# A change to a kernel

A Trainium2 kernel in Tile for eight cores. Each change is traced through the code before it is run; then its result is given, and at the end why.

## The inputs

From the reference program:

~~~python
kernel_name = 'mk_perceiver_d1_seqx_r2_09b28c'
~~~

The reference program's inputs, by name, type and shape, before any split over the cores:

~~~text
x: bfloat16 [8, 128, 512]
ctx_1024: bfloat16 [8, 2048, 512]
L0_xattn_Wq: bfloat16 [512, 512]
L0_xattn_Wk: bfloat16 [512, 512]
L0_xattn_Wv: bfloat16 [512, 512]
L0_xattn_Wo: bfloat16 [512, 512]
L0_xattn_bo: bfloat16 [512]
L0_attn_wq: bfloat16 [512, 1024]
L0_attn_wk_down: bfloat16 [512, 64]
L0_attn_wv_down: bfloat16 [512, 64]
L0_attn_wk_up: bfloat16 [32, 128]
L0_attn_wv_up: bfloat16 [32, 128]
L0_attn_wo: bfloat16 [1024, 512]
L0_ffn_Wg: bfloat16 [512, 8]
L0_ffn_Wu: bfloat16 [8, 512, 1024]
L0_ffn_Wd: bfloat16 [8, 1024, 512]
L0_ffn_W1: bfloat16 [512, 1024]
L0_ffn_W2: bfloat16 [1024, 512]
~~~

## The kernel

This version passes the check below.

~~~python
from concourse import mybir
import concourse.bass as bass
from concourse import masks
from concourse.libnrt import PhysicalAddress
from concourse.replica_groups import get_dma_mask_from_physical, logical_to_physical_core_id
AF = mybir.ActivationFunctionType
ALU = mybir.AluOpType
AX = mybir.AxisListType
BF = mybir.dt.bfloat16
F32 = mybir.dt.float32
RANK = ("core_a", "core_b", "hbm")
def input_shard_spec():
    return {"x": (RANK, None, None), "ctx_1024": (RANK, None, None)}
def kernel(tc, ins, outs):
    nc = tc.nc
    out = outs[0]
    from contextlib import ExitStack
    with ExitStack() as es:
        cst = es.enter_context(tc.tile_pool(name="cst", bufs=1))
        wts = es.enter_context(tc.tile_pool(name="wts", bufs=1))
        wk = es.enter_context(tc.tile_pool(name="wk", bufs=2))
        pp = es.enter_context(tc.psum_pool(name="pp", bufs=1))
        class Banks:
            def __init__(self, ids):
                self.ids, self.i = ids, 0
            def tile(self, shape, dt, name=None):
                b = self.ids[self.i % len(self.ids)]
                self.i += 1
                return pp.tile(shape, dt, name=f"bank{b}")
        pm, ps = Banks([0, 1]), Banks([2, 3, 4, 5])
        x_bf = cst.tile([128, 512], BF, name="x_bf")
        def wload(name, key, k, n, eng=nc.sync, src=None):
            t = wts.tile([128, k, n], BF, name=name)
            s = ins[key][:, :] if src is None else src
            eng.dma_start(out=t[:], in_=s.rearrange("(k p) n -> p k n", p=128))
            return t
        exp_ = es.enter_context(tc.tile_pool(name="exp_", bufs=10))
        big = tc.tile_pool(name="big", bufs=1)
        bigp = big.__enter__()
        ctx = ins["ctx_1024"]
        ctxT = [None] * 4
        def load_ctx(c, parts=1):
            ctxT[c] = bigp.tile([128, 4, 512], BF, name="ctxT", bufs=4)
            w = 512 // parts
            for i in range(parts):
                nc.sync.dma_start_transpose(out=ctxT[c][:, :, i * w:(i + 1) * w],
                                            in_=ctx[0, c * 512 + i * w:c * 512 + (i + 1) * w, :])
        def wbig(name, key, eng, parts=1):
            t = bigp.tile([128, 4, 512], BF, name=name)
            w = 512 // parts
            for i in range(parts):
                eng.dma_start(out=t[:, :, i * w:(i + 1) * w],
                              in_=ins[key][:, i * w:(i + 1) * w].rearrange("(k p) n -> p k n", p=128))
            return t
        wk_t = wbig("wk_t", "L0_xattn_Wk", nc.scalar, 2)
        load_ctx(0, 2)
        nc.sync.dma_start(out=x_bf[:], in_=ins["x"].rearrange("o n d -> (o n) d"))
        wv_t = wbig("wv_t", "L0_xattn_Wv", nc.sync)
        wq_t = wbig("wq_t", "L0_xattn_Wq", nc.sync)
        for c in range(1, 4):
            load_ctx(c)
        seq = [("L0_ffn_W1", None, 4), ("L0_ffn_W2", None, 8)]
        for e in range(8):
            seq += [("L0_ffn_Wu", e, 4), ("L0_ffn_Wd", e, 8)]
        ffw = []
        def load_ffn(pool, tag, cnt):
            for _ in range(cnt):
                key, e, k = seq[len(ffw)]
                t = pool.tile([128, k, 4096 // k], BF, name=tag)
                src = ins[key][:, :] if e is None else ins[key][e]
                nc.sync.dma_start(out=t[:], in_=src.rearrange("(k p) n -> p k n", p=128))
                ffw.append(t)
        wo_t = wload("wo_t", "L0_xattn_Wo", 4, 512)
        bo_t = cst.tile([128, 512], BF, name="bo_t")
        nc.gpsimd.memset(bo_t[:], 0.0)
        sel0 = cst.tile([128, 128], BF, name="sel0")
        nc.gpsimd.memset(sel0[:], 0.0)
        nc.gpsimd.memset(sel0[0:1, :], 1.0)
        nc.sync.dma_start(out=bo_t[0:1, :], in_=ins["L0_xattn_bo"].rearrange("(o d) -> o d", o=1))
        awq_t = wload("awq_t", "L0_attn_wq", 4, 1024)
        dn_t = wts.tile([128, 4, 128], BF, name="dn_t")
        nc.sync.dma_start(out=dn_t[:, :, 0:64], in_=ins["L0_attn_wk_down"].rearrange("(k p) n -> p k n", p=128))
        nc.sync.dma_start(out=dn_t[:, :, 64:128], in_=ins["L0_attn_wv_down"].rearrange("(k p) n -> p k n", p=128))
        kup = wts.tile([128, 2, 128], BF, name="kup")
        vup = wts.tile([128, 2, 128], BF, name="vup")
        nc.gpsimd.memset(kup[:], 0.0)
        nc.gpsimd.memset(vup[:], 0.0)
        for g in range(2):
            nc.sync.dma_start(out=kup[g * 32:(g + 1) * 32, g, :], in_=ins["L0_attn_wk_up"][:, :])
            nc.sync.dma_start(out=vup[64 + g * 32:64 + (g + 1) * 32, g, :], in_=ins["L0_attn_wv_up"][:, :])
        awo_t = wload("awo_t", "L0_attn_wo", 8, 512)
        wg_t = wload("wg_t", "L0_ffn_Wg", 4, 8)
        load_ffn(exp_, "fw", 10)
        ident = cst.tile([128, 128], BF, name="ident")
        masks.make_identity(nc, ident[:])
        cmask = cst.tile([128, 4, 128], BF, name="cmask")
        nc.gpsimd.memset(cmask[:], 0.0)
        nc.gpsimd.affine_select(out=cmask[:], in_=cmask[:], pattern=[[0, 4], [1, 128]],
                                compare_op=ALU.is_ge, fill=-1e30, base=0, channel_multiplier=-1)
        nc.scalar.preload_act_table_set("natural_log_exp_and_others")
        zw = cst.tile([128, 512], BF, name="zw")
        nc.vector.memset(zw[:], 0.0)
        eps = cst.tile([128, 1], F32, name="eps")
        nc.vector.memset(eps[:], 1e-5)
        ones = cst.tile([128, 128], BF, name="ones")
        nc.vector.memset(ones[:], 1.0)
        iota = cst.tile([128, 256], F32, name="iota")
        nc.gpsimd.iota(iota[:], pattern=[[1, 256]], base=0, channel_multiplier=0,
                       allow_small_or_imprecise_dtypes=True)
        tri = cst.tile([128, 128], BF, name="tri")
        nc.gpsimd.memset(tri[:], 1.0)
        nc.gpsimd.affine_select(out=tri[:], in_=tri[:], pattern=[[1, 128]],
                                compare_op=ALU.is_gt, fill=0.0, base=0, channel_multiplier=-1)
        wz = pm.tile([128, 512], F32, name="mm")
        def warm(dst, rhs, n=1):
            for _ in range(n):
                nc.tensor.matmul(dst, zw[:, 0:128], rhs, start=True, stop=True, skip_group_check=True)
        warm(wz[:], zw[:], 8)
        def stats(srcs):
            st = wk.tile([128, 2, 6], F32, name="ln_st")
            for i, sr_ in enumerate(srcs):
                nc.vector.bn_stats(st[:, i, :], sr_)
            mv = wk.tile([128, 2], F32, name="ln_mv")
            nc.vector.bn_aggr(mv[:], st[:, 0:len(srcs), :].rearrange("p a b -> p (a b)"))
            lv = wk.tile([128, 1], F32, name="ln_lv")
            nc.scalar.activation(lv[:], mv[:, 1:2], AF.Ln, bias=eps[:])
            rs = wk.tile([128, 1], F32, name="ln_rs")
            nc.scalar.activation(rs[:], lv[:], AF.Exp, scale=-0.5)
            return mv, rs
        def norm_t(srcs, name):
            mv, rs = stats(srcs)
            xc = cst.tile([128, 512], BF, name=name + "c")
            nmean = wk.tile([128, 1], F32, name="nmean")
            nc.vector.tensor_scalar_mul(nmean[:], mv[:, 0:1], -1.0)
            nc.vector.tensor_scalar(out=xc[:, 0:256], in0=srcs[0], scalar1=mv[:, 0:1], scalar2=None, op0=ALU.subtract)
            nc.scalar.activation(xc[:, 256:512], srcs[1], AF.Identity, bias=nmean[:])
            dg = wk.tile([128, 128], BF, name="dg")
            nc.vector.tensor_scalar(out=dg[:], in0=ident[:], scalar1=rs[:], scalar2=None, op0=ALU.mult)
            o = cst.tile([128, 4, 128], BF, name=name + "T")
            for i in range(2):
                t = pm.tile([128, 2, 128], F32, name="mm")
                for j in range(2):
                    k = i * 2 + j
                    nc.tensor.matmul(t[:, j, :], xc[:, k * 128:(k + 1) * 128], dg[:], start=True, stop=True)
                if i == 0:
                    nc.scalar.copy(o[:, 0:2, :], t[:])
                else:
                    nc.vector.tensor_copy(o[:, 2:4, :], t[:])
            return xc, rs, o
        qT = cst.tile([128, 4, 128], BF, name="qT")
        mv0, rs0 = stats([x_bf[:]])
        xln = cst.tile([128, 512], BF, name="xln")
        nc.vector.tensor_scalar(out=xln[:], in0=x_bf[:], scalar1=mv0[:, 0:1], scalar2=rs0[:],
                                op0=ALU.subtract, op1=ALU.mult)
        xlnT = cst.tile([128, 4, 128], BF, name="xlnT")
        def xtrans():
            t = pm.tile([128, 4, 128], BF, name="mm")
            for k in range(4):
                nc.tensor.transpose(t[:, k, :], xln[:, k * 128:(k + 1) * 128], ident[:])
            nc.scalar.copy(xlnT[:], t[:])
        def qproj():
            for i in range(2):
                qp = ps.tile([128, 2, 128], F32, name="sp")
                for jj in range(2):
                    j = i * 2 + jj
                    for k in range(4):
                        nc.tensor.matmul(qp[:, jj, :], wq_t[:, k, j * 128:(j + 1) * 128], xlnT[:, k, :],
                                         start=(k == 0), stop=(k == 3))
                if i == 0:
                    nc.vector.tensor_copy(qT[:, 0:2, :], qp[:])
                else:
                    nc.scalar.copy(qT[:, 2:4, :], qp[:])
        oacc = [pp.tile([128, 4, 65], F32, name=f"bank{6 + i}") for i in range(2)]
        KTs, vas, pts = {}, {}, {}
        def kproj(c, js, parts=1):
            if c not in KTs:
                KTs[c] = bigp.tile([128, 4, 512], BF, name="KT", bufs=2)
            w = 512 // parts
            kps = [(pm if c else ps).tile([128, 512], F32, name="mm") for j in js]
            for i in range(parts):
                for j, kp in zip(js, kps):
                    for k in range(4):
                        nc.tensor.matmul(kp[:, i * w:(i + 1) * w], wk_t[:, k, j * 128:(j + 1) * 128],
                                         ctxT[c][:, k, i * w:(i + 1) * w], start=(k == 0), stop=(k == 3))
            for j, kp in zip(js, kps):
                if c == 0 and j in (1, 2):
                    nc.scalar.copy(KTs[c][:, j, :], kp[:])
                else:
                    nc.vector.tensor_copy(KTs[c][:, j, :], kp[:])
        def vproj(m):
            c, u = divmod(m, 4)
            if u == 0:
                vas[c] = bigp.tile([128, 4, 8, 65], BF, name="va", bufs=2)
                nc.gpsimd.memset(vas[c][:, :, :, 64:65], 1.0)
            vp = pm.tile([128, 8, 64], F32, name="mm")
            for k in range(4):
                nc.tensor.matmul(vp[:], ctxT[c][:, k, u * 128:(u + 1) * 128], wv_t[:, k, :],
                                 start=(k == 0), stop=(k == 3))
            if m in (0, 4):
                nc.scalar.copy(vas[c][:, u, :, 0:64], vp[:])
            else:
                nc.vector.tensor_copy(vas[c][:, u, :, 0:64], vp[:])
        def scores(ms):
            for m in ms:
                pts[m] = wk.tile([128, 2, 4, 128], BF, name="pt", bufs=4)
            sps = {m: [ps.tile([128, 4, 128], F32, name="sp") for _ in range(2)] for m in ms}
            for m in ms:
                c, u = divmod(m, 4)
                for j in range(4):
                    for par in range(2):
                        r = slice(par * 64, par * 64 + 64)
                        nc.tensor.matmul(sps[m][par][:, j, :], KTs[c][r, j, u * 128:(u + 1) * 128], qT[r, j, :],
                                         start=True, stop=True)
            for m in ms:
                for par in range(2):
                    nc.scalar.activation(pts[m][:, par], sps[m][par][:], AF.Exp, scale=0.125)
        def pv(m):
            c, u = divmod(m, 4)
            for h in range(8):
                nc.tensor.matmul(oacc[h // 4][:, h % 4, :], pts[m][:, h % 2, h // 2, :], vas[c][:, u, h, :],
                                 start=(m == 0 and h % 4 == 0), stop=(m == 15), skip_group_check=True)
        ET = mybir.EngineType
        region = tc.manual_schedule(engines={ET.PE})
        region.__enter__()
        kproj(0, [0, 1], 2)
        kproj(0, [2])
        kproj(0, [3])
        xtrans()
        vproj(0)
        vproj(1)
        qproj()
        vproj(2)
        vproj(3)
        K, V = (lambda c, j: lambda: kproj(c, [j])), (lambda m: lambda: vproj(m))
        work = [[K(1, 0), K(1, 1)], [K(1, 2), K(1, 3), V(4)],
                [V(5), K(2, 0), K(2, 1)], [V(6), K(2, 2), K(2, 3), V(7)],
                [V(8), K(3, 0), K(3, 1), V(9)], [V(10), K(3, 2), K(3, 3), V(11)],
                [V(12), V(13), V(14)], [V(15)]]
        for p in range(8):
            scores([2 * p, 2 * p + 1])
            for i, item in enumerate(work[p]):
                item()
                left = len(work[p]) - 1 - i
                if 0 < p < 7 and left < 2:
                    pv(2 * p - 1 - left)
            if p == 7:
                pv(12)
                pv(13)
        res = []
        for i in range(2):
            res.append(pp.tile([128, 256], F32, name=f"bank{i}"))
            nc.tensor.matmul(res[i][:], ident[:], x_bf[:, i * 256:i * 256 + 256], start=True, stop=False,
                             skip_group_check=True)
            nc.tensor.matmul(res[i][:], sel0[:], bo_t[:, i * 256:i * 256 + 256], start=False, stop=False,
                             skip_group_check=True)
            if i == 0:
                pv(14)
                pv(15)
        pm, ps = Banks([2, 3]), Banks([4, 5, 6, 7])
        big.__exit__(None, None, None)
        late_cm = tc.tile_pool(name="late", bufs=5, reuse_waits="tile")
        late = late_cm.__enter__()
        load_ffn(late, "fl", 5)
        region.__exit__(None, None, None)
        region = tc.manual_schedule(engines={ET.PE, ET.DVE, ET.Activation})
        region.__enter__()
        rs = wk.tile([128, 8, 1], F32, name="rs")
        on = cst.tile([128, 8, 64], BF, name="on")
        for i in range(2):
            hs = slice(i * 4, i * 4 + 4)
            nc.vector.reciprocal(rs[:, hs, :], oacc[i][:, :, 64:65])
            nc.vector.tensor_tensor(out=on[:, hs, :], in0=oacc[i][:, :, 0:64],
                                    in1=rs[:, hs, :].broadcast_to([128, 4, 64]), op=ALU.mult)
        H = [slice(0, 256), slice(256, 512)]
        onf = on[:].rearrange("p h d -> p (h d)")
        wz = pm.tile([128, 512], F32, name="mm")
        warm(wz[:], zw[:], 2)
        oT = cst.tile([128, 4, 128], BF, name="oT")
        for i in range(2):
            t = ps.tile([128, 2, 128], BF, name="sp")
            for j in range(2):
                k = i * 2 + j
                nc.tensor.transpose(t[:, j, :], onf[:, k * 128:(k + 1) * 128], ident[:])
            if i == 0:
                nc.scalar.copy(oT[:, 0:2, :], t[:])
            else:
                nc.vector.tensor_copy(oT[:, 2:4, :], t[:])
        for kk in range(2):
            for i in range(2):
                for k in (2 * kk, 2 * kk + 1):
                    nc.tensor.matmul(res[i][:], oT[:, k, :], wo_t[:, k, H[i]], start=False, stop=(k == 3),
                                     skip_group_check=True)
        wz = pm.tile([128, 512], F32, name="mm")
        warm(wz[:], oT[:].rearrange("p a b -> p (a b)"), 5)
        spm = []
        for g in range(2):
            sp = ps.tile([128, 4, 128], F32, name="sp")
            nc.tensor.matmul(sp[:], ident[:], cmask[:], start=True, stop=False, skip_group_check=True)
            spm.append(sp)
        _, _, x1T = norm_t([r[:] for r in res], "x1")
        lat = pm.tile([128, 128], F32, name="mm")
        for k in range(4):
            nc.tensor.matmul(lat[:], dn_t[:, k, :], x1T[:, k, :], start=(k == 0), stop=(k == 3))
        latT = cst.tile([128, 128], BF, name="latT")
        nc.vector.tensor_copy(latT[:], lat[:])
        q2 = cst.tile([128, 8, 128], BF, name="q2")
        kvs = cst.tile([128, 4, 128], BF, name="kvs")
        def q2mm(dst, h):
            for k in range(4):
                nc.tensor.matmul(dst, awq_t[:, k, h * 128:(h + 1) * 128], x1T[:, k, :], start=(k == 0), stop=(k == 3))
        p2s = []
        def scores2(g):
            for i in range(g + 1):
                w = 4 // (g + 1)
                ws = slice(i * w, i * w + w)
                nc.tensor.matmul(spm[g][:, ws, :], kvs[:, g, :], q2[:, g * 4 + i * w:g * 4 + i * w + w, :],
                                 start=False, stop=True, skip_group_check=True)
            p2 = wk.tile([128, 4, 128], BF, name="p2")
            nc.scalar.activation(p2[:], spm[g][:], AF.Exp, scale=float(128 ** -0.5))
            p2s.append(p2)
        qq = [ps.tile([128, 4, 128], F32, name="sp") for _ in range(2)]
        for h in range(4):
            q2mm(qq[0][:, h, :], h)
        nc.scalar.copy(q2[:, 0:4, :], qq[0][:])
        kk = pm.tile([128, 2, 128], F32, name="mm")
        for g2 in range(2):
            nc.tensor.matmul(kk[:, g2, :], kup[:, g2, :], latT[:], start=True, stop=True)
        nc.vector.tensor_copy(kvs[:, 0:2, :], kk[:])
        vv = pm.tile([128, 2, 128], F32, name="mm")
        nc.tensor.matmul(vv[:], latT[:], vup[:], start=True, stop=True)
        nc.vector.tensor_copy(kvs[:, 2:4, :], vv[:])
        qb = pm.tile([128, 2, 128], F32, name="mm")
        for h in range(4, 6):
            q2mm(qq[1][:, h - 4, :], h)
        nc.scalar.copy(q2[:, 4:6, :], qq[1][:, 0:2, :])
        for h in range(6, 8):
            q2mm(qb[:, h - 6, :], h)
        nc.vector.tensor_copy(q2[:, 6:8, :], qb[:])
        scores2(0)
        wz = pm.tile([128, 512], F32, name="mm")
        warm(wz[:], q2[:, 0:4, :], 1)
        scores2(1)
        yn = cst.tile([128, 8, 128], BF, name="yn")
        yT = cst.tile([128, 8, 128], BF, name="yT")
        r2 = cst.tile([128, 8, 1], F32, name="r2")
        def pv2(g):
            p2 = p2s[g]
            hs = slice(g * 4, g * 4 + 4)
            sm = pm.tile([128, 4, 1], F32, name="mm")
            for hh in range(4):
                nc.tensor.matmul(sm[:, hh, :], p2[:, hh, :], ones[:, 0:1], start=True, stop=True)
            nc.vector.reciprocal(r2[:, hs, :], sm[:])
            yps2 = []
            for i in range(2):
                yp = ps.tile([128, 2, 128], F32, name="sp")
                h0 = g * 4 + i * 2
                for j in range(2):
                    nc.tensor.matmul(yp[:, j, :], p2[:, i * 2 + j, :], kvs[:, 2 + g, :], start=True, stop=True)
                yps2.append(yp)
                if i == 0:
                    nc.vector.tensor_tensor(out=yn[:, h0:h0 + 2, :], in0=yp[:],
                                            in1=r2[:, h0:h0 + 2, :].broadcast_to([128, 2, 128]), op=ALU.mult)
            return yps2[1]
        def yscale(g, yp):
            for j in range(2):
                h = g * 4 + 2 + j
                nc.scalar.activation(yn[:, h, :], yp[:, j, :], AF.Copy, scale=r2[:, h, :])
        def ytrans(p):
            t = pm.tile([128, 2, 128], BF, name="mm")
            for j in range(2):
                nc.tensor.transpose(t[:, j, :], yn[:, p * 2 + j, :], ident[:])
            (nc.vector.tensor_copy if p % 2 else nc.scalar.copy)(yT[:, p * 2:p * 2 + 2, :], t[:])
        def awo(k, i):
            nc.tensor.matmul(res[i][:], yT[:, k, :], awo_t[:, k, H[i]], start=False, stop=(k == 7),
                             skip_group_check=True)
        ps.i += 2
        yscale(0, pv2(0))
        wz = pm.tile([128, 512], F32, name="mm")
        warm(wz[:], p2s[0][:], 1)
        y1 = pv2(1)
        ytrans(0)
        yscale(1, y1)
        ytrans(1)
        for k in range(2):
            awo(k, 0), awo(k, 1)
        ytrans(2)
        ytrans(3)
        for k in range(2, 6):
            awo(k, 0), awo(k, 1)
        for i in range(2):
            for k in range(6, 8):
                awo(k, i)
        wz = pm.tile([128, 512], F32, name="mm")
        warm(wz[:], yT[:, 4:8, :], 6)
        x2c, rs2, x2T = norm_t([r[:] for r in res], "x2")
        gl = wk.tile([128, 1], F32, name="gl")
        nc.scalar.activation(gl[:], x2T[:, 0, 0:1], AF.Gelu)
        x2n = cst.tile([128, 512], BF, name="x2n")
        nc.gpsimd.tensor_scalar(out=x2n[:], in0=x2c[:], scalar1=rs2[:], scalar2=None, op0=ALU.mult)
        def router(xT):
            lg = pm.tile([128, 8], F32, name="mm")
            for k in range(4):
                nc.tensor.matmul(lg[:], xT[:, k, :], wg_t[:, k, :], start=(k == 0), stop=(k == 3))
            return lg
        def top2(lg):
            mx = wk.tile([128, 8], F32, name="mx")
            nc.vector.max(out=mx[:], in_=lg[:])
            mi = wk.tile([128, 8], mybir.dt.uint32, name="mi")
            nc.vector.max_index(out=mi[:], in_max=mx[:], in_values=lg[:])
            mif = wk.tile([128, 2], F32, name="mif")
            nc.vector.tensor_copy(mif[:], mi[:, 0:2])
            return mx, mif
        def gate(mx):
            df = wk.tile([128, 1], F32, name="df")
            nc.vector.tensor_tensor(out=df[:], in0=mx[:, 0:1], in1=mx[:, 1:2], op=ALU.subtract)
            nc.scalar.activation(df[:], df[:], AF.Tanh, scale=0.5)
            cw = wk.tile([128, 2], F32, name="cw")
            nc.vector.tensor_scalar(out=cw[:, 0:1], in0=df[:], scalar1=0.5, scalar2=0.5, op0=ALU.mult, op1=ALU.add)
            nc.vector.tensor_scalar(out=cw[:, 1:2], in0=df[:], scalar1=-0.5, scalar2=0.5, op0=ALU.mult, op1=ALU.add)
            return cw
        lg = router(x2T)
        hTs, srs, xes = {}, {}, {}
        def up(e, f, rhs, hps):
            i, ff = divmod(f, 4)
            if ff == 0:
                hps.append(ps.tile([128, 4, 128], F32, name="sp"))
            u_t = ffw[2 * e + 2]
            o_ = hps[i][:, ff, :]
            for k in range(4):
                r_ = rhs[:, k, 0:128]
                if e >= 0:
                    nc.tensor.matmul(o_.shape_from_register(srs[e]), u_t[:, k, f * 128:(f + 1) * 128],
                                     r_.shape_from_register(srs[e]), start=(k == 0), stop=(k == 3))
                else:
                    nc.tensor.matmul(o_, u_t[:, k, f * 128:(f + 1) * 128], r_, start=(k == 0), stop=(k == 3))
            if ff == 3:
                if i == 0:
                    hTs[e] = wk.tile([128, 8, 128], BF, name="hT")
                ho = hTs[e][:, i * 4:(i + 1) * 4, :]
                if e >= 0:
                    sa = nc.scalar.shape_register(0)
                    nc.scalar.activation(ho.shape_from_register(sa), hps[i][:].shape_from_register(sa), AF.Gelu)
                else:
                    nc.scalar.activation(ho, hps[i][:], AF.Gelu)
        hps = []
        for f in range(5):
            up(-1, f, x2T, hps)
        mx, mif = top2(lg)
        mk1 = wk.tile([128, 8], BF, name="mk1")
        nc.vector.tensor_scalar(out=mk1[:], in0=iota[:, 0:8], scalar1=mif[:, 0:1], scalar2=None, op0=ALU.is_equal)
        mk = wk.tile([128, 8], BF, name="mk")
        nc.vector.scalar_tensor_tensor(out=mk[:], in0=iota[:, 0:8], scalar=mif[:, 1:2], in1=mk1[:],
                                       op0=ALU.is_equal, op1=ALU.add)
        dt_ = pm.tile([128, 8], F32, name="mm")
        nc.tensor.matmul(dt_[:], tri[:], mk[:], start=True, stop=False, skip_group_check=True)
        for e in range(7):
            nc.tensor.matmul(dt_[:, e + 1:8], ones[:], mk[:, e:e + 1].broadcast_to([128, 7 - e]),
                             start=False, stop=(e == 6), skip_group_check=True)
        ct = pm.tile([128, 16], F32, name="mm")
        nc.tensor.matmul(ct[0:1, 0:8], ones[:, 0:1], mk[:], start=True, stop=False, skip_group_check=True)
        for e in range(7):
            nc.tensor.matmul(ct[0:1, 9 + e:16], ones[:, 0:1], mk[:, e:e + 1].broadcast_to([128, 7 - e]),
                             start=False, stop=(e == 6), skip_group_check=True)
        for f in range(5, 8):
            up(-1, f, x2T, hps)
        dst = wk.tile([128, 2], F32, name="dst")
        junk = wk.tile([128, 8], F32, name="junk")
        for i in range(2):
            nc.vector.scalar_tensor_tensor(out=junk[:], in0=iota[:, 0:8], scalar=mif[:, i:i + 1], in1=dt_[:],
                                           op0=ALU.is_equal, op1=ALU.mult, accum_out=dst[:, i:i + 1])
        cti = wk.tile([1, 16], mybir.dt.int32, name="cti")
        nc.vector.tensor_scalar(out=cti[0:1, 0:8], in0=ct[0:1, 0:8], scalar1=40.0, scalar2=128.0, op0=ALU.max,
                                op1=ALU.min)
        nc.vector.tensor_scalar(out=cti[0:1, 9:16], in0=ct[0:1, 9:16], scalar1=256.0, scalar2=None, op0=ALU.min)
        P1 = wk.tile([128, 256], BF, name="P1", bufs=1)
        nc.vector.tensor_scalar(out=P1[:], in0=iota[:], scalar1=dst[:, 0:1], scalar2=None, op0=ALU.is_equal)
        P = wk.tile([128, 256], BF, name="P", bufs=1)
        nc.vector.scalar_tensor_tensor(out=P[:], in0=iota[:], scalar=dst[:, 1:2], in1=P1[:],
                                       op0=ALU.is_equal, op1=ALU.add)
        cw = gate(mx)
        o_v = []
        def shared_down(f):
            for i in range(2):
                nc.tensor.matmul(res[i][:], hTs[-1][:, f, :], ffw[1][:, f, H[i]], start=False, stop=False,
                                 skip_group_check=True)
        def multi_load(eng, lo, hi, mn, mxv):
            return nc.values_load_multi_w_load_instructions(cti[0:1, lo:hi], [eng], min_val=mn, max_val=mxv,
                                                            skip_runtime_bounds_check_because="clamped above")[1]
        for f in range(2):
            shared_down(f)
        n_r = multi_load(ET.PE, 0, 8, 40, 128)
        xcT = cst.tile([128, 4, 384], BF, name="xcT")
        nc.gpsimd.memset(xcT[:, :, 256:384], 0.0)
        xps = []
        for i in range(2):
            xp = pm.tile([128, 2, 256], F32, name="mm")
            for kk in range(2):
                k = i * 2 + kk
                nc.tensor.matmul(xp[:, kk, :], x2n[:, k * 128:(k + 1) * 128], P[:], start=True, stop=True)
            xps.append(xp)
        for c in range(2):
            cs = slice(c * 128, c * 128 + 128)
            nc.scalar.copy(xcT[:, 0:2, cs], xps[0][:, :, cs])
            nc.vector.tensor_copy(xcT[:, 2:4, cs], xps[1][:, :, cs])
        for f in range(2, 4):
            shared_down(f)
        ycT = cst.tile([128, 4, 384], BF, name="ycT")
        yps = []
        for i in range(2):
            yp = pm.tile([128, 2, 128], F32, name="mm")
            nc.tensor.matmul(yp[:], zw[:, 0:128], zw[:, 0:256], start=True, stop=True)
            yps.append(yp)
        def expert_up(e):
            if len(ffw) < 18:
                load_ffn(exp_, "fw", min(2, 18 - len(ffw)))
            srs[e] = nc.tensor.shape_register(e)
            nc.tensor.move_shape([srs[e]], [[(1, n_r[e])]])
            nc.scalar.move_shape([nc.scalar.shape_register(0)], [[(128, 4), (1, n_a[e])]])
            if e == 0:
                xe = xcT
                o_v.append(0)
            else:
                if e == 1:
                    o_v[1:] = multi_load(ET.DVE, 9, 16, 0, 256)
                xe = wk.tile([128, 4, 128], BF, name="xe", bufs=3)
                nc.vector.tensor_copy(xe[:], xcT[:, :, bass.ds(o_v[e], 128)])
            hps = []
            for f in range(8):
                up(e, f, xe, hps)
        def expert_down(e, half):
            d_t = ffw[2 * e + 3]
            for jj in range(2):
                j = half * 2 + jj
                for f in range(8):
                    nc.tensor.matmul(yps[half][:, jj, :].shape_from_register(srs[e]), d_t[:, f, j * 128:(j + 1) * 128],
                                     hTs[e][:, f, :].shape_from_register(srs[e]), start=(f == 0), stop=(f == 7))
            sl = slice(0, 128) if e == 0 else bass.ds(o_v[e], 128)
            nc.vector.tensor_copy(ycT[:, half * 2:half * 2 + 2, sl], yps[half][:])
        region.__exit__(None, None, None)
        region = tc.manual_schedule(engines={ET.PE})
        region.__enter__()
        n_a = multi_load(ET.Activation, 0, 8, 40, 128)
        expert_up(0)
        Pab = []
        for i in range(2):
            Pab.append(wk.tile([128, 256], BF, name=f"Pw{i}", bufs=1))
            nc.gpsimd.tensor_scalar(out=Pab[i][:], in0=iota[:], scalar1=dst[:, i:i + 1], scalar2=cw[:, i:i + 1],
                                    op0=ALU.is_equal, op1=ALU.mult)
        Pw = wk.tile([128, 256], BF, name="Pw", bufs=1)
        nc.gpsimd.tensor_tensor(out=Pw[:], in0=Pab[0][:], in1=Pab[1][:], op=ALU.add)
        PwT = cst.tile([128, 2, 128], BF, name="PwT")
        for e in range(1, 8):
            expert_up(e)
            if e < 5:
                shared_down(e + 3)
            expert_down(e - 1, 0)
            expert_down(e - 1, 1)
            if e == 1:
                rr = wk.tile([128, 16], F32, name="rr")
                nc.vector.tensor_copy(rr[:, 0:8], rs[:].rearrange("p a b -> p (a b)"))
                nc.vector.tensor_copy(rr[:, 8:16], r2[:].rearrange("p a b -> p (a b)"))
                okl = wk.tile([128, 16], F32, name="okl")
                nc.vector.tensor_scalar(out=okl[:], in0=rr[:], scalar1=1e-15, scalar2=None, op0=ALU.is_ge)
                okc = wk.tile([128, 1], F32, name="okc")
                nc.vector.scalar_tensor_tensor(out=rr[:], in0=rr[:], scalar=1e15, in1=okl[:], op0=ALU.is_le, op1=ALU.mult,
                                               accum_out=okc[:])
                okb = wk.tile([128, 1], BF, name="okb")
                nc.vector.tensor_copy(okb[:], okc[:])
            if e == 4:
                fl = ps.tile([128, 1], F32, name="sp")
                nc.tensor.matmul(fl[0:1, :], ones[:, 0:1], okb[:], start=True, stop=True)
                fli = wk.tile([1, 1], mybir.dt.int32, name="fli")
                nc.vector.tensor_scalar(out=fli[:], in0=fl[0:1, :], scalar1=2047.5, scalar2=None, op0=ALU.is_lt)
            if e == 3:
                t = ps.tile([128, 2, 128], BF, name="sp")
                for i in range(2):
                    nc.tensor.transpose(t[:, i, :], Pw[:, i * 128:(i + 1) * 128], ident[:])
                nc.scalar.copy(PwT[:], t[:])
        every = [exp_.tile([128, 8, 256], BF, name="fw") for i in range(2)]
        fins = []
        expert_down(7, 0)
        expert_down(7, 1)
        ts = {}
        for h in range(2):
            for b in range(2):
                ts[h, b] = ps.tile([128, 2, 128], BF, name="sp")
                for jj in range(2):
                    nc.tensor.transpose(ts[h, b][:, jj, :], ycT[:, h * 2 + jj, b * 128:(b + 1) * 128], ident[:])
        for h in range(2):
            ycs = [wk.tile([128, 256], BF, name=f"yc{h}{b}", bufs=1) for b in range(2)]
            (nc.scalar.copy if h == 0 else nc.vector.tensor_copy)(ycs[0][:], ts[h, 0][:].rearrange("p j d -> p (j d)"))
            nc.vector.tensor_copy(ycs[1][:], ts[h, 1][:].rearrange("p j d -> p (j d)"))
            for b in range(2):
                nc.tensor.matmul(res[h][:], PwT[:, b, :], ycs[b][:], start=False, stop=(b == 1), skip_group_check=True)
            fin = wk.tile([128, 256], BF, name="fin")
            nc.scalar.copy(fin[:], res[h][:])
            fins.append(fin)
        unsafe = nc.values_load(fli[0:1, 0:1], min_val=0, max_val=1, skip_runtime_bounds_check_because="0 or 1 by construction")
        late_cm.__exit__(None, None, None)
        with tc.If(unsafe > 0, preferred_fallthrough_block=False), tc.tile_pool(name="sl", bufs=1) as sl:
            pm = ps = Banks([2, 3, 4, 5, 6, 7])
            ctxS = sl.tile([128, 4, 2048], BF, name="A")
            for m in range(16):
                cx = sl.tile([128, 512], BF, name="cx", bufs=2)
                nc.sync.dma_start(out=cx[:], in_=ctx[0, m * 128:(m + 1) * 128, :])
                t = pm.tile([128, 4, 128], BF)
                for k in range(4):
                    nc.tensor.transpose(t[:, k, :], cx[:, k * 128:(k + 1) * 128], ident[:])
                nc.vector.tensor_copy(ctxS[:, :, m * 128:(m + 1) * 128], t[:])
            wkv = sl.tile([128, 8, 512], BF, name="B")
            for i, key in enumerate(("L0_xattn_Wk", "L0_xattn_Wv")):
                nc.sync.dma_start(out=wkv[:, i * 4:i * 4 + 4, :], in_=ins[key].rearrange("(k p) n -> p k n", p=128))
            on = cst.tile([128, 8, 64], BF, name="on")
            def shifted_exp(blocks, scale, n, pdst):
                nb = len(blocks)
                mxs = sl.tile([128, 4], F32, name="mxs", bufs=2)
                for i, b in enumerate(blocks):
                    nc.vector.reduce_max(out=mxs[:, i:i + 1], in_=b, axis=AX.X)
                neg = sl.tile([128, 1], F32, name="neg", bufs=2)
                nc.vector.reduce_max(out=neg[:], in_=mxs[:, 0:nb], axis=AX.X)
                nc.vector.tensor_scalar_mul(neg[:], neg[:], -scale)
                sms = sl.tile([128, 4], F32, name="sms", bufs=2)
                for i, b in enumerate(blocks):
                    nc.scalar.activation(pdst[:, i * n:(i + 1) * n], b, AF.Exp, bias=neg[:], scale=scale,
                                         accum_out=sms[:, i:i + 1])
                inv = sl.tile([128, 1], F32, name="inv", bufs=2)
                nc.vector.reduce_sum(out=inv[:], in_=sms[:, 0:nb], axis=AX.X)
                nc.vector.reciprocal(inv[:], inv[:])
                return inv
            for j in range(4):
                KTs_ = sl.tile([128, 2048], BF, name="KTs")
                Vs = sl.tile([128, 16, 128], BF, name="Vs")
                for c in range(4):
                    kp = pm.tile([128, 512], F32)
                    for k in range(4):
                        nc.tensor.matmul(kp[:], wkv[:, k, j * 128:(j + 1) * 128], ctxS[:, k, c * 512:(c + 1) * 512],
                                         start=(k == 0), stop=(k == 3))
                    nc.vector.tensor_copy(KTs_[:, c * 512:(c + 1) * 512], kp[:])
                    vp = pm.tile([128, 4, 128], F32)
                    for u in range(4):
                        m = c * 4 + u
                        for k in range(4):
                            nc.tensor.matmul(vp[:, u, :], ctxS[:, k, m * 128:(m + 1) * 128],
                                             wkv[:, 4 + k, j * 128:(j + 1) * 128], start=(k == 0), stop=(k == 3))
                    nc.scalar.copy(Vs[:, c * 4:c * 4 + 4, :], vp[:])
                for par in range(2):
                    r = slice(par * 64, par * 64 + 64)
                    blocks = []
                    for c in range(4):
                        b = pm.tile([128, 512], F32)
                        nc.tensor.matmul(b[:], qT[r, j, :], KTs_[r, c * 512:(c + 1) * 512], start=True, stop=True)
                        blocks.append(b[:])
                    P_ = sl.tile([128, 2048], BF, name="P_")
                    inv = shifted_exp(blocks, 0.125, 512, P_)
                    o_ps = pp.tile([128, 64], F32, name="bank0")
                    for c in range(4):
                        t = pm.tile([128, 4, 128], BF)
                        for u in range(4):
                            m = c * 4 + u
                            nc.tensor.transpose(t[:, u, :], P_[:, m * 128:(m + 1) * 128], ident[:])
                        PT = sl.tile([128, 4, 128], BF, name="PT", bufs=2)
                        nc.vector.tensor_copy(PT[:], t[:])
                        for u in range(4):
                            m = c * 4 + u
                            nc.tensor.matmul(o_ps[:], PT[:, u, :], Vs[:, m, r], start=(m == 0), stop=(m == 15))
                    nc.scalar.activation(on[:, 2 * j + par, :], o_ps[:], AF.Copy, scale=inv[:])
            def tblocks(src, n, name):
                o = cst.tile([128, n, 128], BF, name=name)
                for i in range(0, n, 4):
                    t = pm.tile([128, 4, 128], BF)
                    for k in range(4):
                        nc.tensor.transpose(t[:, k, :], src[:, (i + k) * 128:(i + k + 1) * 128], ident[:])
                    nc.vector.tensor_copy(o[:, i:i + 4, :], t[:])
                return o
            oT = tblocks(on[:].rearrange("p h d -> p (h d)"), 4, "oT")
            res = [pp.tile([128, 256], F32, name=f"bank{i}") for i in range(2)]
            for i in range(2):
                nc.tensor.matmul(res[i][:], ident[:], x_bf[:, H[i]], start=True, stop=False, skip_group_check=True)
                nc.tensor.matmul(res[i][:], sel0[:], bo_t[:, H[i]], start=False, stop=False, skip_group_check=True)
                for k in range(4):
                    nc.tensor.matmul(res[i][:], oT[:, k, :], wo_t[:, k, H[i]], start=False, stop=(k == 3),
                                     skip_group_check=True)
            _, _, x1T = norm_t([r[:] for r in res], "x1")
            lat = pm.tile([128, 128], F32)
            for k in range(4):
                nc.tensor.matmul(lat[:], dn_t[:, k, :], x1T[:, k, :], start=(k == 0), stop=(k == 3))
            latT = cst.tile([128, 128], BF, name="latT")
            nc.vector.tensor_copy(latT[:], lat[:])
            kvp = pm.tile([128, 4, 128], F32)
            for g in range(2):
                nc.tensor.matmul(kvp[:, g, :], kup[:, g, :], latT[:], start=True, stop=True)
            nc.tensor.matmul(kvp[:, 2:4, :], latT[:], vup[:], start=True, stop=True)
            kvs = cst.tile([128, 4, 128], BF, name="kvs")
            nc.vector.tensor_copy(kvs[:], kvp[:])
            cmn = sl.tile([128, 128], BF, name="cmn")
            nc.gpsimd.memset(cmn[:], 0.0)
            nc.gpsimd.affine_select(out=cmn[:], in_=cmn[:], pattern=[[-1, 128]], compare_op=ALU.is_ge, fill=-1e30,
                                    base=0, channel_multiplier=1)
            yn = cst.tile([128, 8, 128], BF, name="yn")
            for h in range(8):
                qp = pm.tile([128, 128], F32)
                for k in range(4):
                    nc.tensor.matmul(qp[:], awq_t[:, k, h * 128:(h + 1) * 128], x1T[:, k, :], start=(k == 0),
                                     stop=(k == 3))
                qh = sl.tile([128, 128], BF, name="qh", bufs=2)
                nc.vector.tensor_copy(qh[:], qp[:])
                b = pm.tile([128, 128], F32)
                nc.tensor.matmul(b[:], ident[:], cmn[:], start=True, stop=False)
                nc.tensor.matmul(b[:], qh[:], kvs[:, h // 4, :], start=False, stop=True)
                ph = sl.tile([128, 128], BF, name="ph", bufs=2)
                inv = shifted_exp([b[:]], float(128 ** -0.5), 128, ph)
                t = pm.tile([128, 128], BF)
                nc.tensor.transpose(t[:], ph[:], ident[:])
                phT = sl.tile([128, 128], BF, name="phT", bufs=2)
                nc.vector.tensor_copy(phT[:], t[:])
                yp = pm.tile([128, 128], F32)
                nc.tensor.matmul(yp[:], phT[:], kvs[:, 2 + h // 4, :], start=True, stop=True)
                nc.scalar.activation(yn[:, h, :], yp[:], AF.Copy, scale=inv[:])
            yT = tblocks(yn[:].rearrange("p h d -> p (h d)"), 8, "yT")
            for i in range(2):
                for k in range(8):
                    nc.tensor.matmul(res[i][:], yT[:, k, :], awo_t[:, k, H[i]], start=False, stop=(k == 7),
                                     skip_group_check=True)
            _, _, x2T = norm_t([r[:] for r in res], "x2")
            mx, mif = top2(router(x2T))
            cw = gate(mx)
            cwe = sl.tile([128, 8], F32, name="cwe")
            cwt = sl.tile([128, 8], F32, name="cwt")
            nc.vector.tensor_scalar(out=cwt[:], in0=iota[:, 0:8], scalar1=mif[:, 0:1], scalar2=cw[:, 0:1],
                                    op0=ALU.is_equal, op1=ALU.mult)
            nc.vector.tensor_scalar(out=cwe[:], in0=iota[:, 0:8], scalar1=mif[:, 1:2], scalar2=cw[:, 1:2],
                                    op0=ALU.is_equal, op1=ALU.mult)
            nc.vector.tensor_tensor(out=cwe[:], in0=cwe[:], in1=cwt[:], op=ALU.add)
            acc = sl.tile([128, 512], F32, name="acc")
            for i in range(2):
                nc.vector.tensor_copy(acc[:, H[i]], res[i][:])
            for e in range(-1, 8):
                ws = []
                for i, tag in enumerate("AB"):
                    key, ee, k = seq[2 * e + 2 + i]
                    w_ = sl.tile([128, k, 4096 // k], BF, name=tag)
                    nc.sync.dma_start(out=w_[:], in_=(ins[key][:, :] if ee is None else ins[key][ee]).rearrange(
                        "(k p) n -> p k n", p=128))
                    ws.append(w_)
                hT_ = sl.tile([128, 8, 128], BF, name="hTs")
                for i in range(2):
                    hp = pm.tile([128, 4, 128], F32)
                    for ff in range(4):
                        f = i * 4 + ff
                        for k in range(4):
                            nc.tensor.matmul(hp[:, ff, :], ws[0][:, k, f * 128:(f + 1) * 128], x2T[:, k, :],
                                             start=(k == 0), stop=(k == 3))
                    nc.scalar.activation(hT_[:, i * 4:i * 4 + 4, :], hp[:], AF.Gelu)
                yp = pm.tile([128, 512], F32)
                for f in range(8):
                    nc.tensor.matmul(yp[:], hT_[:, f, :], ws[1][:, f, :], start=(f == 0), stop=(f == 7))
                nc.vector.scalar_tensor_tensor(out=acc[:], in0=yp[:], scalar=1.0 if e < 0 else cwe[:, e:e + 1],
                                               in1=acc[:], op0=ALU.mult, op1=ALU.add)
            for h in range(2):
                nc.gpsimd.tensor_copy(fins[h][:], acc[:, H[h]])
        GROUPS = [range(4, 8), range(1, 4)]
        with tc.collective(replica_groups=[list(range(8))], shared_outs=[every[0][:], every[1][:]], sems=4) as cc:
            for arm in tc.SwitchCoreId([ET.Pool]):
                first, rank = arm.logical - arm.logical % 8, arm.logical % 8
                phys = [logical_to_physical_core_id(first + r, arm.node_id_4 & 1, trn_type="TRN2") for r in range(8)]
                emask = [get_dma_mask_from_physical(p, phys[0]) for p in phys]
                if rank == 0:
                    cc.wait_entry_barrier(synchronizes=[every[0][:], every[1][:]])
                    for h in range(2):
                        for g in range(2):
                            cc.wait_inc(cc.sems[2 * h + g], sum(bin(emask[r]).count("1") for r in GROUPS[g]),
                                        acquire=[every[h][:, GROUPS[g][0]:GROUPS[g][-1] + 1, :]])
                    continue
                to = PhysicalAddress.from_phys(phys[0])
                for h in range(2):
                    cc.remote_dma(every[h][:, rank, :], fins[h][:], remote_sem=cc.sems[2 * h + (rank not in GROUPS[0])],
                                  pid=to.pnc, routing_id=to.rid, dma_engine_mask=emask[rank])
        region.__exit__(None, None, None)
        ov = out.rearrange("r p f -> p r f")
        with tc.If(nc.sync.partition_id() == 0):
            for h in range(2):
                nc.sync.dma_start(out=ov[:, 0, H[h]], in_=fins[h][:])
            for h in range(2):
                for g in GROUPS:
                    sl = slice(g[0], g[-1] + 1)
                    nc.sync.dma_start(out=ov[:, sl, H[h]], in_=every[h][:, sl, :])
~~~

## The check

Each version is built for the chip and then run in the instruction-level simulator with its race detector on. The run must end, and the outputs must be finite and agree with the reference within bounds. A version can fail by a data race, a semaphore race, a deadlock, NaN or inf, wrong values, a read of memory that it has not written, or a refusal by the build. The simulator fills memory that was never written with NaN and refuses most reads of bytes that still belong to an earlier tile. Tile gives a tile its slot at its first write; tiles of one tag take their slots in the order in which the code first writes them, while other ready work may be reordered; a deadlock over slots is found when the kernel is built. The race detector takes semaphore waits and drains, with what follows from them, as order. Queue order serves between TensorE's matmuls and transposes, except in the row-tile case below; on another engine it does not order a compute instruction's write after an earlier compute instruction's read, whatever the distance. It also counts as data races, when nothing orders them, two engines on one PSUM bank and 32-partition quadrant, reads included; two matmuls from different row tiles of one tiling mode into one bank and quadrant; and two Pool instructions in which different Q7 cores both read or both write the same 16 partitions, the cores being counted from each operand's start partition. A wait on an engine's compute instruction covers its earlier compute instructions. Most reads of SBUF or PSUM bytes last written under another tensor's name are refused, padding included.

## Change 1, to the kernel above

~~~diff
--- before.py
+++ after.py
@@ -578,6 +578,7 @@
                 nc.scalar.copy(PwT[:], t[:])
         every = [exp_.tile([128, 8, 256], BF, name="fw") for i in range(2)]
         fins = []
+        yps[:] = [ps.tile([128, 2, 128], F32, name="sp") for _ in range(2)]
         expert_down(7, 0)
         expert_down(7, 1)
         ts = {}
~~~

### Trace

1. The diff has one hunk. After `fins = []` and before the two `expert_down(7, ...)` calls, `yps[:] = [ps.tile([128, 2, 128], F32, name="sp") for _ in range(2)]` replaces the contents of the list `yps` in place. It touches two PSUM tags of `ps` (banks 4 to 7), the turn of the four `ts` tiles, and the users of `yps` in expert 7. No semaphore or SBUF size changes.

2. Does the Python name reach the users? `expert_down` closes over `yps`, and the slice assignment mutates that same list, so `yps[half]` is a new tile for e = 7. Experts 0 to 6 were traced earlier with the old tiles. This closes: only the two calls for e = 7 change.

3. Which banks? `ps = Banks([4, 5, 6, 7])` starts at i = 0. `oT` takes 0 and 1, `spm` 2 and 3, `qq` 4 and 5; `ps.i += 2` makes i 8. `pv2(0)` takes 8, 9 and `pv2(1)` 10, 11. The shared expert takes 12, 13; experts 0 to 3 take 14 to 21; `PwT`'s `t` takes 22; expert 4 takes 23, 24; `fl` takes 25; experts 5, 6, 7 take 26 and 27, 28 and 29, 30 and 31. The new tiles take 32 and 33, banks 4 and 5. The `ts` tiles then take 34 to 37: banks 6, 7, 4, 5.

4. Could the slots deadlock? Banks 4 and 5 last held expert 6's `hps`, whose last readers are its Gelu activations; nothing later uses them. `ts[1, 0]` and `ts[1, 1]` need banks 4 and 5 released by the DVE copies into `ycT`. The transposes of `ts` read `ycT`, and those copies precede them in the code and wait on no `ts` tile. Banks 6 and 7 are released by expert 7's Gelu, which `expert_down(7, ...)` already needs. No cycle is found.

5. Is there a bank conflict? The new tiles lie alone in banks 4 and 5, while `res` stays in banks 0 and 1. Tile orders the Gelu of expert 6 before the matmuls that reuse the slot, and the matmuls before the copy. No unordered pair appears.

6. Who writes the new tiles before they are read? The writes are `nc.tensor.matmul(yps[half][:, jj, :].shape_from_register(srs[e]), ...)`. The register for e = 7 is set by `nc.tensor.move_shape([srs[e]], [[(1, n_r[e])]])`, so each jj writes n_r[7] of its 128 columns. The read is `nc.vector.tensor_copy(ycT[:, half * 2:half * 2 + 2, sl], yps[half][:])`, which has no shape register: all 2 x 128 columns.

7. How large is n_r[7]? `cti[0:1, 0:8]` is the count clamped by `scalar1=40.0` and `scalar2=128.0`. There are 128 tokens with two experts each, 256 assignments over 8 experts, 32 on average. A width of 128 would need every token to choose expert 7. With a width of 40, the matmuls write columns 0 to 39 and 128 to 167; columns 40 to 127 and 168 to 255 are read without a write to this tile.

8. Is there any other writer? The old tiles had one: `nc.tensor.matmul(yp[:], zw[:, 0:128], zw[:, 0:256], start=True, stop=True)` wrote zeros to all 256 columns once, and experts 0 to 7 then overwrote parts of the same tile. That loop runs before `expert_up` and reaches only the old pair. The `first_mm` flag does not help: the Trainium skill's PSUM page says it clears bits, not data, and bytes the matmul does not write keep old data. The remaining columns therefore belong to expert 6's `hps` tile.

9. Would the values be wrong as well? Expert 7 stores at `bass.ds(o_v[7], 128)`, and o_v[7] plus its true count is 256. The surplus columns land at 256 and above, while `ts` reads `ycT` only in blocks b = 0 and 1, columns 0 to 255. The stale data would not reach the output; the numbers give no earlier failure. But the DVE copy itself still reads those bytes, and the check refuses that read whatever becomes of the values.

10. Operand legality: F32 PSUM output of 1 KiB in a 2 KiB bank, read by DVE, is legal. No space grows, since the tags already hold full banks.

11. Weighing: deadlock, race and build refusal close in steps 4, 5 and 10. The first fault met is the full-width copy of `yps[0]` for expert 7, on every schedule, unless the router sends all 128 tokens to expert 7. The forecast is a refused read of bytes that still belong to an earlier tile.

Verdict before the run: it reads memory that it has not written, or goes out of bounds (chance of passing: 5 in 100).

### Result

The version read memory that it had not written, or went out of bounds.

~~~text
concourse.bass_interp.WorkerFailure: Worker process crashed during simulation: 1 (exit code 1), 2 (exit code 1), 3 (exit code 1), 4 (exit code 1), 5 (exit code 1), 6 (exit code 1), 7 (exit code 1), 8 (exit code 1)
Worker 1 raised RuntimeError: Attempt to read data for psum tensor bank4_1878 (id: 129) accessed memory that's potentially conflicting with
- bank4_1051 (line 29, id: 103)
- bank4_1282 (line 29, id: 113)
~~~

## Trying a fix

Steps 6 and 7 found this: bank4_1878 is the new yps[0], read full width after partial writes. bank4_1051 and bank4_1282 are earlier holders of bank 4, likely not only expert 6's tile, as step 8 held. Both new tiles need the old pair's full-width zero write.

~~~diff
--- before.py
+++ after.py
@@ -580,4 +580,6 @@
         fins = []
         yps[:] = [ps.tile([128, 2, 128], F32, name="sp") for _ in range(2)]
+        for yp in yps:
+            nc.tensor.matmul(yp[:], zw[:, 0:128], zw[:, 0:256], start=True, stop=True)
         expert_down(7, 0)
         expert_down(7, 1)
~~~

Each new tile gets all 256 columns written before the narrower matmuls, which follow in the TensorE queue, so the full-width copy reads only its own bytes. The zero matmuls become the first writes of banks 4 and 5 and wait for expert 6's Gelu. The ts tiles still follow the DVE copies. The remaining risk is a slot order or a later read that the crash hid; no cycle or second narrow write is seen, so passing is likely. Chance of passing: 94 in 100.

The patched version passed the check.

The run confirms that a full-width first write of each new tile removes the refused read; the patched version was not run on a chip. It cures the fault and keeps the new accumulators, at the price of two more TensorE matmuls. "likely not only expert 6's tile" guesses at owners: counted back in code order, likely neither named tile is expert 6's. Narrowing the DVE copy would need a run-time width for expert 7 on DVE, which no printed line sets up.

## Why change 1 failed

The check's rule decides the case: a read such as this DVE copy's, of bytes last written under another tensor's name, is refused, whatever becomes of the values. Before the change, one full-width zero matmul into each tile of the old pair, kept for all eight experts, protected the copy.

By the code a chip would likely be unharmed: o_v[7] plus expert 7's count is 256, so stale columns land at `ycT` 256 and beyond, which the final transposes never read. There the patch would change no output; what it removes is the read of stale bytes itself.

The trace in hindsight. The forecast was right. Steps 6 and 7 decided it, with step 8's finding that the new pair has no other writer. Step 8 is false in "The remaining columns therefore belong to expert 6's `hps` tile". Expert 6's matmuls also write only n_r[6] columns per block, and the message names ids 103 and 113; at one id per PSUM tile in code order, expert 6's bank-4 tile would be 125. The older owners are likely the first `hps` tiles of the shared expert and of expert 1. The recount of step 3 holds: turns 32 and 33 fall on banks 4 and 5. The failing version reached the simulation, so the build found no deadlock in it, and the patched version passed. Step 9's stale values were not tested, since the patched version has none.

To carry over. When a change replaces a PSUM tile that register-shaped matmuls fill only in part, look for the write that initialised the rest of the old tile, and check that every column read from the new tile has first been written under the new tile's own name.
